# Second expert layer: sharing the gated-hidden split and the output evacuation between the Vector and Scalar engines

A Trainium2 kernel in raw Bass, reviewed for correctness before it was run.

## The reference

~~~python
import numpy as np
import jax
import jax.numpy as jnp
def _softmax(x, axis=-1):
    return jax.nn.softmax(x, axis=axis)
def _gelu(x):
    return jax.nn.gelu(x, approximate=True)
def _silu(x):
    return jax.nn.silu(x)
def _sigmoid(x):
    return jax.nn.sigmoid(x)
def _layernorm(x, axis=-1, eps=1e-05):
    m = jnp.mean(x, axis=axis, keepdims=True)
    v = jnp.var(x, axis=axis, keepdims=True)
    return (x - m) / jnp.sqrt(v + eps)
def _scatter_add(tgt, idx, src, axis=0):
    return tgt.at[idx].add(src)
def _segment_sum(src, seg, n):
    return jax.ops.segment_sum(src, seg, n)
kernel_name = 'mk_seq_postln_d2_jaxref_r8_9ca7a5'
def setup_inputs(seed: int=0):
    np.random.seed(seed)
    _w = jnp.asarray
    def _L0_attn_setup():
        import jax, jax.numpy as jnp
        import numpy as np
        NUM_HEADS = 16
        WINDOW = 32
        LN_EPS = 1e-05
        key = jax.random.key(seed)
        k1, k2, k3 = jax.random.split(key, 3)
        B, L, D = (2, 256, 128)
        x = jax.random.normal(k1, (B, L, D), dtype=jnp.float32)
        w_qkv = jax.random.normal(k2, (3 * D, D), dtype=jnp.float32) * 0.02
        w_out = jax.random.normal(k3, (D, D), dtype=jnp.float32) * 0.02
        gamma = jnp.ones((D,), dtype=jnp.float32)
        beta = jnp.zeros((D,), dtype=jnp.float32)
        return {'x': x, 'w_qkv': w_qkv, 'w_out': w_out, 'gamma': gamma, 'beta': beta}
    _L0_attn_in = _L0_attn_setup()
    def _L0_ffn_setup():
        import jax, jax.numpy as jnp
        import numpy as np
        B, L, D = (4, 64, 128)
        E, TOP_K = (16, 4)
        F = 4 * D
        key = jax.random.key(seed)
        ks = jax.random.split(key, 6)
        scale = 0.02
        return {'x': jax.random.normal(ks[0], (B, L, D), jnp.float32), 'keys': jax.random.normal(ks[1], (E, D), jnp.float32), 'w1': jax.random.normal(ks[2], (E, F, D), jnp.float32) * scale, 'b1': jnp.zeros((E, F), jnp.float32), 'w2': jax.random.normal(ks[3], (E, D, F), jnp.float32) * scale, 'b2': jnp.zeros((E, D), jnp.float32), 'rw': jax.random.normal(ks[4], (E, D), jnp.float32) * scale, 'rb': jnp.zeros((E,), jnp.float32)}
    _L0_ffn_in = _L0_ffn_setup()
    def _L1_attn_setup():
        import jax, jax.numpy as jnp
        import numpy as np
        B, T, D, C = (4, 1024, 128, 64)
        key = jax.random.key(seed)
        k1, k2, k3 = jax.random.split(key, 3)
        out = jax.random.normal(k1, (B, T, D), jnp.float32)
        W_write = jax.random.normal(k2, (D, D), jnp.float32) / np.float32(np.sqrt(D))
        W_read = jax.random.normal(k3, (D, D), jnp.float32) / np.float32(np.sqrt(D))
        decay = jnp.float32(4.6)
        log_alpha = jnp.log(jnp.float32(0.03))
        return {'out': out, 'W_write': W_write, 'W_read': W_read, 'decay': decay, 'log_alpha': log_alpha}
    _L1_attn_in = _L1_attn_setup()
    def _L1_ffn_setup():
        import jax, jax.numpy as jnp
        import numpy as np
        D_MODEL = 128
        HIDDEN = 512
        NUM_EXPERTS = 8
        TOP_K = 2
        DEPTH = 12
        DEPTH_SCALE = 1.0 / np.sqrt(DEPTH)
        key = jax.random.key(seed)
        k_x, k_r, k_g, k_u, k_d = jax.random.split(key, 5)
        s_in = 1.0 / np.sqrt(D_MODEL)
        s_hid = 1.0 / np.sqrt(HIDDEN)
        return {'x': jax.random.normal(k_x, (2, 256, D_MODEL), dtype=jnp.float32), 'Wr': jax.random.normal(k_r, (D_MODEL, NUM_EXPERTS), dtype=jnp.float32) * s_in, 'Wg': jax.random.normal(k_g, (NUM_EXPERTS, D_MODEL, HIDDEN), dtype=jnp.float32) * s_in, 'Wu': jax.random.normal(k_u, (NUM_EXPERTS, D_MODEL, HIDDEN), dtype=jnp.float32) * s_in, 'Wd': jax.random.normal(k_d, (NUM_EXPERTS, HIDDEN, D_MODEL), dtype=jnp.float32) * s_hid}
    _L1_ffn_in = _L1_ffn_setup()
    _d = {'L0_attn_x': _L0_attn_in['x'], 'L0_attn_w_qkv': _L0_attn_in['w_qkv'], 'L0_attn_w_out': _L0_attn_in['w_out'], 'L0_attn_gamma': _L0_attn_in['gamma'], 'L0_attn_beta': _L0_attn_in['beta'], 'L0_ffn_keys': _L0_ffn_in['keys'], 'L0_ffn_w1': _L0_ffn_in['w1'], 'L0_ffn_b1': _L0_ffn_in['b1'], 'L0_ffn_w2': _L0_ffn_in['w2'], 'L0_ffn_b2': _L0_ffn_in['b2'], 'L0_ffn_rw': _L0_ffn_in['rw'], 'L0_ffn_rb': _L0_ffn_in['rb'], 'L1_attn_W_write': _L1_attn_in['W_write'], 'L1_attn_W_read': _L1_attn_in['W_read'], 'L1_attn_decay': _L1_attn_in['decay'], 'L1_attn_log_alpha': _L1_attn_in['log_alpha'], 'L1_ffn_Wr': _L1_ffn_in['Wr'], 'L1_ffn_Wg': _L1_ffn_in['Wg'], 'L1_ffn_Wu': _L1_ffn_in['Wu'], 'L1_ffn_Wd': _L1_ffn_in['Wd']}
    _x0 = _d['L0_attn_x']
    _d['L0_attn_x'] = jax.random.normal(jax.random.fold_in(jax.random.key(seed), 1), (8, 512, 128), dtype=_x0.dtype)
    del _x0
    return _d
def reference(L0_attn_x, L0_attn_w_qkv, L0_attn_w_out, L0_attn_gamma, L0_attn_beta, L0_ffn_keys, L0_ffn_w1, L0_ffn_b1, L0_ffn_w2, L0_ffn_b2, L0_ffn_rw, L0_ffn_rb, L1_attn_W_write, L1_attn_W_read, L1_attn_decay, L1_attn_log_alpha, L1_ffn_Wr, L1_ffn_Wg, L1_ffn_Wu, L1_ffn_Wd):
    def _L0_attn_ref(x, w_qkv, w_out, gamma, beta):
        import jax, jax.numpy as jnp
        import numpy as np
        NUM_HEADS = 16
        WINDOW = 32
        LN_EPS = 1e-05
        B, L, D = x.shape
        H = NUM_HEADS
        HD = D // H
        residual = x
        mu = jnp.mean(x, axis=-1, keepdims=True)
        var = jnp.mean(jnp.square(x - mu), axis=-1, keepdims=True)
        xn = (x - mu) * jax.lax.rsqrt(var + LN_EPS) * gamma + beta
        qkv = jnp.einsum('bld,ed->ble', xn, w_qkv).reshape(B, L, 3, H, HD)
        qkv = jnp.transpose(qkv, (2, 0, 3, 1, 4))
        q, k, v = (qkv[0], qkv[1], qkv[2])
        scores = jnp.einsum('bhqd,bhkd->bhqk', q, k) / jnp.sqrt(jnp.float32(HD))
        idx = jnp.arange(L)
        band = jnp.abs(idx[:, None] - idx[None, :]) <= WINDOW // 2
        scores = jnp.where(band[None, None], scores, -jnp.inf)
        attn = jax.nn.softmax(scores, axis=-1)
        out = jnp.einsum('bhqk,bhkd->bhqd', attn, v)
        out = jnp.transpose(out, (0, 2, 1, 3)).reshape(B, L, D)
        return residual + jnp.einsum('bld,ed->ble', out, w_out)
    def _L0_ffn_ref(x, keys, w1, b1, w2, b2, rw, rb):
        import jax, jax.numpy as jnp
        import numpy as np
        B, L, D = (4, 64, 128)
        E, TOP_K = (16, 4)
        F = 4 * D
        diff = x[:, :, None, :] - keys
        dist2 = jnp.sum(diff * diff, axis=-1)
        logits = -dist2 + jnp.einsum('bld,ed->ble', x, rw) + rb
        topv, topi = jax.lax.top_k(logits, TOP_K)
        w = jax.nn.softmax(topv, axis=-1)
        hidden = jax.nn.gelu(jnp.einsum('bld,efd->blef', x, w1) + b1, approximate=False)
        exp_out = jnp.einsum('blef,edf->bled', hidden, w2) + b2
        sel = jnp.take_along_axis(exp_out, topi[..., None], axis=2)
        fused = jnp.sum(w[..., None] * sel, axis=2)
        return fused
    def _L1_attn_ref(out, W_write, W_read, decay, log_alpha):
        import jax, jax.numpy as jnp
        import numpy as np
        B, T, D, C = (4, 1024, 128, 64)
        Bd, Td, Dd = out.shape
        nC = Td // C
        out32 = out.astype(jnp.float32)
        gamma = jax.nn.sigmoid(decay)
        log_gamma = jnp.log(gamma)
        v = out32 @ W_write.T
        wk = jnp.pad(out32[:, :-1], ((0, 0), (1, 0), (0, 0)))
        rk = out32
        p = jnp.arange(C)
        diffs = jnp.maximum(p[:, None] - 1 - p[None, :], 0)
        causal = (p[:, None] > p[None, :]).astype(jnp.float32)
        M = jnp.exp(diffs * log_gamma) * causal
        dec_inter = gamma ** p
        gw = gamma ** (C - 1 - p)
        gC = gamma ** C
        def chunk(x):
            return x.reshape(Bd, nC, C, Dd).transpose(1, 0, 2, 3)
        rk_c, wk_c, v_c = (chunk(rk), chunk(wk), chunk(v))
        def body(W, xs):
            r, w, vv = xs
            inter = jnp.einsum('bde,bce->bcd', W, r) * dec_inter[None, :, None]
            S = jnp.einsum('bcd,bed->bce', r, w)
            intra = jnp.einsum('bce,bed->bcd', S * M, vv)
            W_new = gC * W + jnp.einsum('bcd,bce->bde', vv * gw[None, :, None], w)
            return (W_new, inter + intra)
        W0 = jnp.zeros((Bd, Dd, Dd), jnp.float32)
        _, reads = jax.lax.scan(body, W0, (rk_c, wk_c, v_c))
        reads = reads.transpose(1, 0, 2, 3).reshape(Bd, Td, Dd)
        alpha = jnp.exp(log_alpha)
        return out + alpha * (reads @ W_read.T).astype(out.dtype)
    def _L1_ffn_ref(x, Wr, Wg, Wu, Wd):
        import jax, jax.numpy as jnp
        import numpy as np
        D_MODEL = 128
        HIDDEN = 512
        NUM_EXPERTS = 8
        TOP_K = 2
        DEPTH = 12
        DEPTH_SCALE = 1.0 / np.sqrt(DEPTH)
        B, T, C = x.shape
        flat_x = x.reshape(-1, C)
        logits = flat_x @ Wr
        top_vals, top_idx = jax.lax.top_k(logits, TOP_K)
        rw = jax.nn.softmax(top_vals.astype(jnp.float32), axis=-1).astype(x.dtype)
        combine = jnp.sum(rw[..., None] * jax.nn.one_hot(top_idx, NUM_EXPERTS, dtype=x.dtype), axis=1)
        g = jnp.einsum('nc,ech->neh', flat_x, Wg)
        u = jnp.einsum('nc,ech->neh', flat_x, Wu)
        h = jax.nn.silu(g) * u
        eo = jnp.einsum('neh,ehc->nec', h, Wd) * DEPTH_SCALE
        out = jnp.einsum('ne,nec->nc', combine, eo)
        return out.reshape(B, T, C)
    x = L0_attn_x
    x = _layernorm(x + _L0_attn_ref(x, L0_attn_w_qkv, L0_attn_w_out, L0_attn_gamma, L0_attn_beta), axis=-1)
    x = _layernorm(x + _L0_ffn_ref(x, L0_ffn_keys, L0_ffn_w1, L0_ffn_b1, L0_ffn_w2, L0_ffn_b2, L0_ffn_rw, L0_ffn_rb), axis=-1)
    x = _layernorm(x + _L1_attn_ref(x, L1_attn_W_write, L1_attn_W_read, L1_attn_decay, L1_attn_log_alpha), axis=-1)
    x = _layernorm(x + _L1_ffn_ref(x, L1_ffn_Wr, L1_ffn_Wg, L1_ffn_Wu, L1_ffn_Wd), axis=-1)
    return x
_drawn_inputs = setup_inputs
def setup_inputs(seed=0):
    import zlib
    import numpy as np
    out = dict(_drawn_inputs(seed))
    spreads = {'L0_attn_gamma': (1.0, 0.6),
     'L0_attn_beta': (0.0, 0.8),
     'L0_ffn_b1': (0.0, 0.271),
     'L0_ffn_b2': (0.0, 0.1),
     'L0_ffn_rb': (0.0, 2.0)}
    factors = {'L0_attn_w_qkv': 5.028, 'L0_attn_w_out': 4.802, 'L0_ffn_rw': 36.12}
    for name, (base, spread) in spreads.items():
        noise = np.random.default_rng([zlib.crc32(name.encode()), seed]).standard_normal(out[name].shape)
        drawn = base * np.exp(spread * noise) if base else spread * noise
        out[name] = jnp.asarray(drawn.astype(out[name].dtype))
    for name, factor in factors.items():
        out[name] = (out[name] * factor).astype(out[name].dtype)
    return out
~~~

## The kernel before

This version passed the check below.

Parts that the change does not touch are left out, as marked.

~~~python
from contextlib import ExitStack
import concourse.bass as bass
from concourse import mybir
F32 = mybir.dt.float32
BF16 = mybir.dt.bfloat16
U32 = mybir.dt.uint32
I32 = mybir.dt.int32
ALU = mybir.AluOpType
ACT = mybir.ActivationFunctionType
AX = mybir.AxisListType.X
P = 128
D = 128
B, L = 8, 512
T = L // P
NT = B * T
H, HD = 16, 8
HALF = 16
G = 4
WIN = [0, 96, 192, 288, 384]
QLO = [0, 112, 208, 304, 400, 512]
NW = len(WIN)
NQ = [QLO[w + 1] - QLO[w] for w in range(NW)]
V1 = HD + 1
EPS = 1e-5
NEG = -1.0e30
TILE = 256
S2 = TILE // P
HID = 512
NC_H = HID // P
CH = 512
E0, K0 = 16, 4
E1, K1 = 8, 2
REGION = B * L + TILE
W_COLS = 2 * E0 * HID + 3 * E1 * HID
CHUNKS = W_COLS // CH
CPB = CHUNKS // B
W1_AT, W2_AT = 0, E0 * HID
WG_AT = 2 * E0 * HID
WU_AT = WG_AT + E1 * HID
WD_AT = WU_AT + E1 * HID
SCALE = float(HD) ** -0.5
DEPTH_SCALE = 12.0 ** -0.5
DVE_STEPS = 26
STACK_BANK = [1, 1, 0, 1, 1, 0, 1, 0]
DVE_STEPS_1 = 21
DVE_STEPS_2 = 4
C_IDENT, C_NEG, C_IOTA, C_BASE, C_NHALF, C_ROW, C_STEP = 0, 128, 130, 146, 162, 166, 167
C_NMAT, C_CAUSAL = 183, 183 + L
C_EVEN = C_CAUSAL + L
C_COLS = C_EVEN + 1
CB_IDENT, CB_TRI, CB_ONES, CB_BAND, CB_SEL = 0, 128, 256, 384, 896
CB_COLS = CB_SEL + H * P
# ... lines 53 to 55 left out
PAIRS = max_tiles(E0, K0) // 2
# ... lines 57 to 75 left out
def program(nc, x_in, w_all, wq_s, wk_s, wv_t, wo_t, gamma, beta, keys_t, rw_t, rb, b1, b2,
            w_write, w_read_t, decay, log_alpha, wr, const, const_b, out, stop=9):
    ctx = ExitStack()
    with ctx:
        scope = ctx
        def sb(name, shape, dt=F32):
            return scope.enter_context(nc.sbuf_tensor(name, shape, dt))
        def pb(name):
            return ctx.enter_context(nc.psum_tensor(name, [P, 512], F32))
        def sem(name):
            return ctx.enter_context(nc.semaphore(name))
# ... lines 87 to 209 left out
        vv = sb("vv", [P, T, D])
        pm = sb("pm", [P, T, L])
        decay_m = sb("decay_m", [P, L])
        ow = sb("ow", [P, 2, T, D])
        scope.close()
        s_bank = [pb("s0"), pb("s1")]
        t_bank = [pb("t0"), pb("t1")]
        avbank = pb("avbank")
        proj = [pb("proj0"), pb("proj1")]
        xbank = pb("xbank")
        av = avbank[:, 0:H * V1].rearrange("p (i t v) -> p i t v", i=G, t=4)
        lg_ps = avbank[:, 192:192 + T * E0].rearrange("p (t e) -> p t e", t=T)
        rk_ps = avbank[:, 320:320 + T * E0].rearrange("p (t e) -> p t e", t=T)
        rt_lg = xbank[:, 64:64 + T * E0].rearrange("p (t e) -> p t e", t=T)
        nm_ps = xbank[0:H, 256:384]
        ao_ps = xbank[:, 384:512]
        rank_ps = xbank[:, 0:T * E0].rearrange("p (t e) -> p t e", t=T)
        xt_bank, h_bank, y_bank = xbank, s_bank + t_bank, [avbank, proj[0]]
        v_bank, ws_bank, r_bank = avbank, t_bank, proj[0]
        tiles = [max_tiles(E0, K0), max_tiles(E1, K1)]
        experts = [E0, E1]
        top = [K0, K1]
        xs = [nc.dram_tensor(f"xs{n}", [experts[n] * REGION, D], F32).ap() for n in range(2)]
        ys = [nc.dram_tensor(f"ys{n}", [(tiles[n] + 2) * TILE, D], F32).ap() for n in range(2)]
        (loaded, loaded_act, loaded_later, hi_done, lo_done, pool_step, dve_step, routes_ready, init_done, var_ready, rstd_ready, v_high, low_even, low_odd,
         xhat_ready, xhat_turned, xn_ready, proj_ready, half_ready, stack_ready, v_ready, v_copied,
         s_ready, max_done, nm_ready, nm_split, st_ready, exp_done, av_ready, ao_ready, ao_turned,
         ao_copied, o_ready, y_ready, var2_ready, rstd2_ready, x1_ready, x1_turned, x1_copied, x1_kept,
         stored, keys_ready, wc_ready, gamma_ready, decay_ready, expd_ready,
         y2_ready, var3_ready, rstd3_ready, x2_ready, x2_turned, x2_copied, vv_ready, vv_copied,
         ws_ready, decayed, reads_ready, y3_ready, comb_done, out_ready, yf_ready, dlog_ready) = [
            sem(n) for n in (
                "loaded loaded_act loaded_later hi_done lo_done pool_step dve_step routes_ready init_done var_ready rstd_ready v_high low_even low_odd "
                "xhat_ready xhat_turned xn_ready proj_ready half_ready stack_ready v_ready v_copied "
                "s_ready max_done nm_ready nm_split st_ready exp_done av_ready ao_ready ao_turned "
                "ao_copied o_ready y_ready var2_ready rstd2_ready x1_ready x1_turned x1_copied x1_kept "
                "stored keys_ready wc_ready gamma_ready decay_ready expd_ready "
                "y2_ready var3_ready rstd3_ready x2_ready x2_turned x2_copied vv_ready vv_copied "
                "ws_ready decayed reads_ready y3_ready comb_done out_ready yf_ready dlog_ready").split()]
        def pair_of(name):
            return [sem(name + "0"), sem(name + "1")]
        (lg_ready, d_ready, e_ready, mask_ready, rank_ready, rank_used, slots_ready, carry_ready, cnt_ready,
         table_ready, table_turned, table_kept, tails_ready, tails_stored, g_turned, xhi_done, xlo_done,
         h_ready, act_done, split_done, yp_ready, y_done, tile_step, rows_ready, slot_settled) = [
            pair_of(n) for n in (
                "lg_ready d_ready e_ready mask_ready rank_ready rank_used slots_ready carry_ready cnt_ready "
                "table_ready table_turned table_kept tails_ready tails_stored g_turned xhi_done xlo_done "
                "h_ready act_done split_done yp_ready y_done tile_step rows_ready slot_settled").split()]
        xg_loaded = [pair_of("xg_loaded0_"), pair_of("xg_loaded1_")]
        y_stored = [pair_of("y_stored0_"), pair_of("y_stored1_")]
        gathered = [pair_of("gathered0_"), pair_of("gathered1_")]
        scattered1 = pair_of("scattered1_")
        o_stored = pair_of("o_stored")
        raw_in = [sem("raw_in0"), sem("raw_in1")]
        scattered = [sem("scattered0"), sem("scattered1")]
        x_tiles = x_in.rearrange("b (t p) d -> p (b t) d", p=P)
        def tile_rounds(j, par):
            return 8 * (j - par)
        def more_pairs(eng, n):
            return eng.value_load(table[0:1, 2 * PAIRS + 2:2 * PAIRS + 3], min_val=B * L * top[n] // (2 * TILE) - 1,
                                  max_val=tiles[n] // 2 - 1)
        def experts_of(eng, n, p, count):
# ... lines 272 to 276 left out
            return values
        def over_tiles(eng, n, tile, ch=None, steps=0, use=True):
            more = more_pairs(eng, n)
            last_tile = 2 * more + 1
            def one(j, par, first, last, e_before, e):
                if ch:
                    ch.base, ch.n = steps * j, 0
# ... lines 284 to 315 left out
        LOADS, LOADS_ACT, LOADS_LATER = 11, 4, 5
# ... lines 317 to 320 left out
        def _(sp):
            for dst, src in [(xres[:, 0:T, :], x_tiles[:, 0:T, :]), (cf[:, 0:C_NMAT], const[:, 0:C_NMAT]),
# ... lines 323 to 326 left out
                             (dec[:, 1:2], log_alpha.to_broadcast([P, 1]))]:
                sp.dma_start(dst, src).then_inc(loaded, 16)
            for dst, src in [(xres[:, T:NT, :], x_tiles[:, T:NT, :]), (wo[:, :], wo_t), (b1_sb[:, :], b1),
                             (wr_sb[:, :], wr), (cf[:, C_NMAT:C_COLS], const[:, C_NMAT:C_COLS])]:
                sp.dma_start(dst, src).then_inc(loaded_later, 16)
            for k in range(2):
                sp.dma_start(w_raw[:, k, :], w_all[:, k * CH:(k + 1) * CH]).then_inc(raw_in[k], 16)
            with sp.Fori(1, CHUNKS // 2) as c:
                for k in range(2):
                    sp.wait_ge(lo_done, 2 * c + k - 1)
                    sp.dma_start(w_raw[:, k, :], w_all[:, bass.ds((2 * c + k) * CH, CH)]).then_inc(raw_in[k], 16)
            if stop == 1:
                sp.wait_ge(x1_kept, B)
# ... lines 340 to 353 left out
            def expert_tiles(n):
                def load(j, par):
                    row = sp.value_load(table[0:1, bass.ds(j, 1)], min_val=0, max_val=experts[n] * REGION - TILE)
                    sp.dma_start(xg[:, par, :, :].rearrange("p s d -> p (s d)"),
                                 xs[n][bass.ds(row, TILE), :].rearrange("(p s) d -> p (s d)", s=S2)
                                 ).then_inc(xg_loaded[n][par], 16)
                def tile(j, par, first, last, e_before, e):
                    if not last:
                        sp.wait_ge(g_turned[n], j + 1)
# ... lines 363 to 371 left out
            sp.wait_ge(x1_ready, B)
            sp.dma_start(b2_sb[:, :, :].rearrange("p e d -> p (e d)"), b2.to_broadcast([P, E0 * D])).then_inc(loaded, 16)
            fill_tails(0)
            expert_tiles(0)
# ... lines 376 to 383 left out
        def _(pool):
# ... lines 385 to 391 left out
            pool.memset(ones_f[:, :], 1.0)
            pool.memset(v2[:, :, :, :, HD:V1], 1.0).then_inc(init_done, 1)
            pool.wait_ge(loaded, 16 * LOADS)
            def rstd_of(b):
                pool.wait_ge(var_ready, b + 1)
                pool.tensor_tensor(rstd[:, :], ve[:, :], nhalf, ALU.pow).then_inc(rstd_ready, 1)
            def low_of(win, w, g):
                pool.wait_ge(exp_done, G * win + g + 1)
                width = 4 * NQ[w]
                pool.tensor_tensor(prob_lo[:, g, 0:width], prob[:, g % 2, 0:width], prob_hi[:, g, 0:width],
                                   ALU.subtract).then_inc(low_odd, 1)
            def body(b, i, par, prev, nxt, nxt2):
                done = 0
# ... lines 405 to 526 left out
        def _(dve):
# ... lines 528 to 531 left out
            dve.scalar_tensor_tensor(out=g_route[:, :], in0=keys_sb[:, 0, :], scalar=2.0, in1=keys_sb[:, 1, :],
                                     op0=ALU.mult, op1=ALU.add)
            dve.wait_ge(routes_ready, 1)
            ch.link(dve.tensor_tensor(c_route[:, :], rb_sb[:, :], rt_lg[:, 0, :], ALU.subtract))
            def stats(src, st, m, v, ready):
                for t in range(T):
                    ins = dve.bn_stats(st[:, t, :], src(t))
# ... lines 539 to 542 left out
                ch.link(ins)
                dve.tensor_scalar(v[:, :], m[:, :, 1], EPS, None, ALU.add).then_inc(ready, 1)
            def prep_stats(b):
                stats(lambda t: xres[:, b * T + t, :], stat, mv, ve, var_ready)
            def prep_xhat(b):
                dve.wait_ge(rstd_ready, b + 1)
                dve.wait_ge(xhat_turned, b)
                for t in range(T):
# ... lines 551 to 553 left out
            def prep_stack(b, par, j):
                dve.wait_ge(half_ready, 2 * G * b + j + 1)
                dst = (qst if j < G else kst)[:, par, j % G, :]
                dve.scalar_tensor_tensor(out=dst, in0=hi16[:, j % 2, :], scalar=neg_low[:, j // G:j // G + 1],
                                         in1=proj[STACK_BANK[j]][:, :], op0=ALU.mult,
                                         op1=ALU.add).then_inc(stack_ready, 1)
            def value_low(b, par):
                for part, (bank, ws) in enumerate(((proj[1], range(0, 4)), (proj[0], range(4, 5)))):
                    dve.wait_ge(v_high, 2 * b + part + 1)
                    for w in ws:
                        at = (w % 4) * P
# ... lines 565 to 572 left out
            def prob_low(win, w, g):
                dve.wait_ge(exp_done, G * win + g + 1)
                width = 4 * NQ[w]
                dve.tensor_tensor(prob_lo[:, g, 0:width], prob[:, g % 2, 0:width], prob_hi[:, g, 0:width],
                                  ALU.subtract).then_inc(low_even, 1)
            def split_max(win):
                dve.wait_ge(nm_ready, win + 1)
                ch.link(dve.tensor_copy(nm_t[0:H, :], nm_ps))
                dve.tensor_tensor(nm_t[32:32 + H, :], nm_ps, nm_t[0:H, :], ALU.subtract).then_inc(nm_split, 1)
            def divide(win, beside=None):
                dve.wait_ge(av_ready, win + 1)
# ... lines 584 to 587 left out
                dve.tensor_tensor(ao[:, :].rearrange("p (t i d) -> p i t d", t=4, i=G), av[:, :, :, 0:HD],
                                  bc(rden[:, :, :], 3, HD), ALU.mult).then_inc(ao_ready, 1)
            def take_logits(n, b):
                dve.wait_ge(lg_ready[n], b + 1)
# ... lines 592 to 595 left out
            def choose(n):
# ... lines 597 to 606 left out
                dve.tensor_tensor(dtop[:, :, 0:k_n], mx8[:, :, 0:k_n], mx8[:, :, 0:1].to_broadcast([P, T, k_n]),
                                  ALU.subtract).then_inc(d_ready[n], 1)
                ch.link(dve.tensor_copy(idf[:, :, 0:k_n], ix8[:, :, 0:k_n]))
            def mark(n):
# ... lines 611 to 616 left out
                with nc.allow_low_precision(reason="the sums are 0 or 1"):
                    dve.tensor_reduce(mk, oh.rearrange("p t k e -> p t e k"), AX.X, ALU.add).then_inc(mask_ready[n], 1)
            def take_ranks(n, b, ranks):
                e_n = experts[n]
                dve.wait_ge(rank_ready[n], b + 1)
                dve.tensor_tensor(r2[:, :, 0:e_n], ranks[:, :, 0:e_n], bc(base_e[:, 0:e_n], 1, T),
                                  ALU.add).then_inc(rank_used[n], 1)
            def weigh(n, b):
                e_n, k_n = experts[n], top[n]
# ... lines 626 to 648 left out
            def tile_table(n):
                e_n = experts[n]
                dve.wait_ge(cnt_ready[n], 1)
                ch.link(dve.tensor_copy(cnt[:, 0:e_n], xbank[:, 0:e_n]))
                dve.tensor_tensor(tails[0:1, 0:e_n], cnt[0:1, 0:e_n], base_e[0:1, 0:e_n], ALU.add).then_inc(tails_ready[n], 1)
                ch.link(dve.tensor_tensor(over[:, 0:e_n, :], cnt[:, 0:e_n].unsqueeze(2).to_broadcast([P, e_n, E0]),
                                          bc(steps, 1, e_n), ALU.is_gt))
# ... lines 656 to 666 left out
                dve.tensor_tensor(tile_e[:, 4:5], tile_e[:, 0:1], tile_e[:, 3:4], ALU.mult)
                dve.tensor_tensor(tile_e[:, 5:6], tile_e[:, 2:3], tile_e[:, 3:4], ALU.mult).then_inc(table_ready[n], 1)
                ch.link(dve.tensor_tensor(shift[:, 0:e_n], ntile_sum[:, 0:e_n], ntile[:, 0:e_n], ALU.subtract))
                ch.link(dve.tensor_scalar(shift[:, 0:e_n], shift[:, 0:e_n], float(TILE), None, ALU.mult))
                ch.link(dve.tensor_tensor(shift[:, 0:e_n], shift[:, 0:e_n], base_e[:, 0:e_n], ALU.subtract))
                dve.wait_ge(table_turned[n], 1)
                in_pairs = xbank[0:1, 0:P].rearrange("o (p two) -> o p two", two=2)
                dve.tensor_copy(quads[0:1, :, 0:2], in_pairs[:, 0:PAIRS, :])
                dve.tensor_copy(quads[0:1, :, 2:4], in_pairs[:, 1:PAIRS + 1, :])
                dve.tensor_copy(table[0:1, 0:2 * PAIRS + 2], xbank[0:1, P:P + 2 * PAIRS + 2])
                dve.tensor_copy(table[0:1, 2 * PAIRS + 2:2 * PAIRS + 3], xbank[0:1, 2 * P:2 * P + 1]).then_inc(table_kept[n], 1)
            def expert_tiles(n):
                ch = Chain(dve, tile_step[n])
                def lo_of(j, par):
                    dve.wait_ge(xhi_done[n], j + 1)
                    dve.tensor_tensor(xt_lo[:, par, :], xt_bank[:, 0:TILE], xt_hi[:, par, :],
                                      ALU.subtract).then_inc(xlo_done[n], 1)
                def split(j, par, half, src):
                    c = slice(2 * half, 2 * half + 2)
                    ch.link(dve.tensor_copy(h_hi[:, par, c, :], src[:, c, :]))
                    dve.tensor_tensor(h_lo[:, par, c, :], src[:, c, :], h_hi[:, par, c, :],
                                      ALU.subtract).then_inc(split_done[n], 1)
                def take_out(j, par, e):
                    dve.wait_ge(yp_ready[n], j + 1)
                    dve.wait_ge(y_stored[n][par], tile_rounds(j, par))
                    src = y_bank[par][:, 0:S2 * D].rearrange("p (s d) -> p s d", s=S2)
                    if n == 0:
                        ins = dve.tensor_tensor(ysb[:, par, :, :], src,
                                                b2_sb[:, bass.ds(e, 1), :].to_broadcast([P, S2, D]), ALU.add)
                    else:
                        ins = dve.tensor_copy(ysb[:, par, :, :], src)
                    ins.then_inc(y_done[n], 1)
                def tile(j, par, first, last, e_before, e):
                    if not last:
                        lo_of(j + 1, 1 - par)
                    for half in range(2):
                        if n == 0:
                            dve.wait_ge(act_done[n], 2 * j + half + 1)
                            split(j, par, half, act_out)
                        else:
                            for c in range(2 * half, 2 * half + 2):
                                dve.wait_ge(act_done[n], NC_H * j + c + 1)
                                ins = dve.tensor_tensor(hid[:, c, :], act_out[:, c, :], h_bank[c][:, TILE:2 * TILE], ALU.mult)
                                ch.link(ins)
                            split(j, par, half, hid)
                    if not first:
                        take_out(j - 1, 1 - par, e_before)
                dve.wait_ge(table_kept[n], 1)
                lo_of(0, 0)
                last_tile, e = over_tiles(dve, n, tile, ch, 2 if n == 0 else 6, use=n == 0)
                take_out(last_tile, 1, e)
            def output_rows(n):
                e_n, m = experts[n], NT * top[n]
                sel_e = choice[:, 0:m, 0:e_n]
                ch.link(dve.tensor_tensor(sel_e, bc(iota_e[:, 0:e_n], 1, m),
                                          bc(eres[n][:, :, :].rearrange("p t k -> p (t k)"), 2, e_n), ALU.is_equal))
                ch.link(dve.tensor_tensor(sel_e, sel_e, bc(shift[:, 0:e_n], 1, m), ALU.mult))
                rows = eres[n][:, :, :].rearrange("p t k -> p (t k)")
                ch.link(dve.tensor_reduce(rows, sel_e, AX.X, ALU.add))
                ch.link(dve.tensor_tensor(rows, rows, sres[n][:, :, :].rearrange("p t k -> p (t k)"), ALU.add))
                dve.tensor_copy(gres[n][:, :, :].rearrange("p t k -> p (t k)"), rows).then_inc(rows_ready[n], 1)
            def combine(n, b, count, par, ks):
                k_n = top[n]
                if 0 in ks:
                    ch.link(dve.tensor_copy(wsel[:, :, 0:k_n], wres[:, bass.ds(b * T, T), 0:k_n]))
                    dve.wait_ge(gathered[n][par], 16 * T * k_n * count)
                for k in ks:
                    for t in range(T):
                        before = xres[:, b * T + t, :] if k == 0 else y[:, t, :]
                        ins = dve.scalar_tensor_tensor(out=y[:, t, :], in0=gat[:, par, t, k, :],
                                                       scalar=wsel[:, t, k:k + 1], in1=before,
                                                       op0=ALU.mult, op1=ALU.add)
                    if k < k_n - 1:
                        ch.link(ins)
                    else:
# ... lines 742 to 756 left out
            def linear_body(b, i, par, nxt, nxt2):
# ... lines 758 to 760 left out
                for e in range(T):
# ... lines 762 to 764 left out
                    dve.tensor_tensor(pm[:, e, 0:L - e * P], ws_bank[e % 2][:, 0:L - e * P],
                                      decay_m[:, 0:L - e * P], ALU.mult).then_inc(decayed, 1)
                more((2, 3))
                if nxt:
                    y_stats()
                dve.wait_ge(reads_ready, b + 1)
                dve.scalar_tensor_tensor(out=y3[:, :, :].rearrange("p t d -> p (t d)"),
                                         in0=x2w[:, :, :].rearrange("p t d -> p (t d)"), scalar=2.0,
                                         in1=r_bank[:, :], op0=ALU.mult, op1=ALU.add).then_inc(y3_ready, 1)
                dve.wait_ge(y3_ready, b + 1)
                stats(lambda t: y3[:, t, :], stat3, mv3, ve3, var3_ready)
# ... lines 776 to 793 left out
            def residual(b):
                dve.wait_ge(o_ready, b + 1)
                dve.scalar_tensor_tensor(out=y[:, :, :].rearrange("p t d -> p (t d)"),
                                         in0=xres[:, bass.ds(b * T, T), :].rearrange("p t d -> p (t d)"), scalar=2.0,
                                         in1=proj[0][:, :], op0=ALU.mult, op1=ALU.add).then_inc(y_ready, 1)
            def residual_stats(b):
                dve.wait_ge(y_ready, b + 1)
# ... lines 801 to 859 left out
            for j in range(2 * G):
                prep_stack(0, 0, j)
                if j == 1:
                    dve.wait_ge(loaded_later, 16 * LOADS_LATER)
                    prep_stats(1)
                if j == 5:
# ... lines 866 to 897 left out
            dve.wait_ge(expd_ready, 1)
            dve.tensor_tensor(decay_m[:, :], decay_m[:, :], causal, ALU.mult).then_inc(decay_ready, 1)
            dve.wait_ge(decay_ready, 1)
            combine(0, 0, 1, 0, range(K0))
# ... lines 902 to 910 left out
        def _(act):
            for dst, src in [(wqs[:, :], wq_s), (wks[:, :], wk_s), (cb[:, :], const_b), (wv[:, :], wv_t)]:
                act.dma_start(dst, src).then_inc(loaded_act, 16)
            act.wait_ge(loaded, 16 * LOADS)
            def prep(b):
                act.wait_ge(xhat_turned, b + 1)
                nc.scalar.activation(xn_t[:, :], proj[0][:, :], ACT.Identity, bias=gb[:, 1:2],
                                     scale=gb[:, 0:1]).then_inc(xn_ready, 1)
            def half(b, j):
                act.wait_ge(proj_ready, 2 * G * b + j + 1)
                nc.scalar.copy(hi16[:, j % 2, :], proj[STACK_BANK[j]][:, :]).then_inc(half_ready, 1)
            def values(b, par):
                act.wait_ge(v_ready, 2 * b + 1)
                for w in range(4):
                    ins = nc.scalar.copy(v2[:, par, w, :, 0:HD],
                                         proj[1][:, w * P:w * P + P].rearrange("p (h d) -> p h d", h=H))
                ins.then_inc(v_high, 1)
                act.wait_ge(v_ready, 2 * b + 2)
                nc.scalar.copy(v2[:, par, 4, :, 0:HD],
                               proj[0][:, 0:P].rearrange("p (h d) -> p h d", h=H)).then_inc(v_high, 1)
            def keep_turned(win, w):
                lo, hi = QLO[w], QLO[w + 1]
                act.wait_ge(ao_turned, win + 1)
                nc.scalar.copy(ao_t[:, lo:hi], ao_ps[:, 0:NQ[w]]).then_inc(ao_copied, 1)
            def probs(win, w, g):
                act.wait_ge(st_ready, G * win + g + 1)
                if g >= 2:
                    act.wait_ge((low_even, low_odd)[g % 2], 2 * win + 1)
                width = 4 * NQ[w]
                nc.scalar.activation(prob[:, g % 2, 0:width], t_bank[g % 2][:, 0:width], ACT.Exp, scale=SCALE)
                nc.scalar.activation(prob_hi[:, g, 0:width], t_bank[g % 2][:, 0:width], ACT.Exp,
                                     scale=SCALE).then_inc(exp_done, 1)
            def copy_x1(b):
                act.wait_ge(x1_turned, b + 1)
                nc.scalar.copy(x1_t, proj[0][:, :]).then_inc(x1_copied, 1)
            def body(b, i, par, prev, nxt, nxt2):
                done = 0
                for w in range(NW):
# ... lines 949 to 963 left out
                    if w == 4 and prev:
                        route(0, b - 1)
                    if w == 1 and nxt:
                        half(b + 1, 2)
                    if w == 2 and nxt:
                        half(b + 1, 4)
                        half(b + 1, 5)
                    if w == 3 and nxt:
                        values(b + 1, 1 - par)
                    for k in range(done, done + (2 if w >= 2 * NW - CPB else 1)):
                        act.wait_ge(raw_in[(par * CPB + k) % 2], 16 * (CPB * i + (par * CPB + k) // 2 + 1))
                        nc.scalar.copy(w_hi[:, bass.ds((b * CPB + k) * CH, CH)],
                                       w_raw[:, (par * CPB + k) % 2, :]).then_inc(hi_done, 1)
                        done = k + 1
            def route(n, b):
                act.wait_ge(d_ready[n], b + 1)
                nc.scalar.activation(etop[:, :, 0:top[n]], dtop[:, :, 0:top[n]], ACT.Exp).then_inc(e_ready[n], 1)
            def expert_tiles(n):
                def hi_of(j, par):
                    act.wait_ge(g_turned[n], j + 1)
                    nc.scalar.copy(xt_hi[:, par, :], xt_bank[:, 0:TILE]).then_inc(xhi_done[n], 1)
                def tile(j, par, first, last, e_before, e):
                    if not last:
                        hi_of(j + 1, 1 - par)
                    act.wait_ge(split_done[n], 2 * j)
                    for c in range(NC_H):
                        if n == 0:
                            if c % 2 == 0:
                                act.wait_ge(h_ready[n], 2 * j + c // 2 + 1)
                            ins = nc.scalar.activation(
                                act_out[:, c, :], h_bank[2 * par + c // 2][:, (c % 2) * TILE:(c % 2 + 1) * TILE],
                                ACT.Gelu, bias=b1_sb[:, bass.ds(e * NC_H + c, 1)])
                            if c % 2 == 1:
                                ins.then_inc(act_done[n], 1)
                        else:
                            act.wait_ge(h_ready[n], NC_H * j + c + 1)
                            nc.scalar.activation(act_out[:, c, :], h_bank[c][:, 0:TILE],
                                                 ACT.Silu).then_inc(act_done[n], 1)
                act.wait_ge(table_kept[n], 1)
                hi_of(0, 0)
                over_tiles(act, n, tile, use=n == 0)
            def keep_x2_turned(b):
                act.wait_ge(x2_turned, b + 1)
                nc.scalar.copy(x2_t[:, 1:L + 1], proj[1][:, :]).then_inc(x2_copied, 1)
            def linear_body(b, i, par, nxt, nxt2):
                act.wait_ge(vv_ready, b + 1)
                nc.scalar.copy(vv[:, :, :].rearrange("p t d -> p (t d)"), v_bank[:, :]).then_inc(vv_copied, 1)
                if nxt:
                    keep_x2_turned(b + 1)
                act.wait_ge(x1_turned, B + b + 1)
                nc.scalar.copy(x1_t, xbank[:, :]).then_inc(x1_copied, 1)
                nc.scalar.copy(xres[:, bass.ds(b * T, T), :], x1w[:, par, :, :]).then_inc(x1_kept, 1)
                route(1, b)
            nc.scalar.activation(dexp[:, :], dec[:, 0:1], ACT.Exp, scale=-1.0).then_inc(gamma_ready, 1)
            nc.scalar.activation(alpha[:, :], dec[:, 1:2], ACT.Exp).then_inc(gamma_ready, 1)
            act.wait_ge(gamma_ready, 2)
            nc.scalar.activation(dlog[:, :], dexp[:, :], ACT.Ln, bias=1.0).then_inc(dlog_ready, 1)
            act.wait_ge(wc_ready, 1)
            nc.scalar.activation(wc[:, :], avbank[:, 0:D], ACT.Identity, scale=alpha[:, 0:1])
            act.wait_ge(init_done, 1)
            prep(0)
            for j in range(2 * G):
                half(0, j)
            values(0, 0)
            over_attention(act, body)
# ... lines 1029 to 1033 left out
            expert_tiles(0)
            act.wait_ge(dlog_ready, 1)
            act.wait_ge(init_done, 2)
            act.wait_ge(loaded_later, 16 * LOADS_LATER)
            nc.scalar.activation(decay_m[:, :], nmat, ACT.Exp, scale=dlog[:, 0:1]).then_inc(expd_ready, 1)
            keep_x2_turned(0)
# ... lines 1040 to 1042 left out
        def _(pe):
            pe.wait_ge(loaded, 16 * LOADS)
            pe.wait_ge(keys_ready, 1)
            pe.wait_ge(init_done, 1)
            pe.matmul(rt_lg[:, 0, :], ones_f[:, :], keys2[:, :], start=True, stop=True).then_inc(routes_ready, 1)
            pe.matmul(avbank[:, 0:D], ww_sb[:, 0, :], ww_sb[:, 1, :], start=True, stop=True).then_inc(wc_ready, 1)
            def turn(b):
# ... lines 1050 to 1053 left out
            def stacks(b, j):
                if j >= 1:
                    pe.wait_ge(stack_ready, 2 * G * b + max(j - 1, 1) + (j == 4))
                src = (wqs if j < G else wks)[:, (j % G) * P:(j % G + 1) * P]
                pe.matmul(proj[STACK_BANK[j]][:, :], src, xn_t[:, :], start=True, stop=True).then_inc(proj_ready, 1)
            def values(b):
                pe.wait_ge(stack_ready, 2 * G * b + 7)
# ... lines 1061 to 1065 left out
                pe.matmul(proj[0][:, 0:P], xn_t[:, WIN[4]:WIN[4] + P], wv[:, :], start=True,
                          stop=True).then_inc(v_ready, 1)
            def scores(win, w, par, g, first=False):
                if not first or g >= 2:
                    pe.wait_ge(max_done, G * win + g - 1)
# ... lines 1071 to 1090 left out
            def weighted(win, w, par, g):
                if g == 0 and not (w == 0 and type(win) is int and win == 0):
                    pe.wait_ge(ao_ready, win)
                pe.wait_ge((low_even, low_odd)[g % 2], 2 * win + g // 2 + 1)
                for t in range(4):
                    hi, lo = (x[:, g, t * NQ[w]:t * NQ[w] + P] for x in (prob_hi, prob_lo))
# ... lines 1097 to 1211 left out
            def expert_tiles(n):
# ... lines 1213 to 1222 left out
                    pe.matmul(dst, w_h, xt_lo[:, par, :], start=False, stop=False)
                    return pe.matmul(dst, w_l, xt_hi[:, par, :], start=False, stop=True)
                def outputs(j, par, e):
                    pe.wait_ge(y_done[n], j)
                    for half in range(2):
                        pe.wait_ge(split_done[n], 2 * j + half + 1)
                        for k in range(S2):
                            dst, rows = y_bank[par][:, k * D:(k + 1) * D], slice(k * P, (k + 1) * P)
                            for c in (2 * half, 2 * half + 1):
                                at = e * HID + ((W2_AT, WD_AT)[n] + c * D)
                                w_h, w_l = w_hi[:, bass.ds(at, D)], w_lo[:, bass.ds(at, D)]
                                for m, (x, w) in enumerate(((h_hi, w_h), (h_hi, w_l), (h_lo, w_h))):
                                    ins = pe.matmul(dst, x[:, par, c, rows], w, start=(c == 0 and m == 0 and k == 0),
                                                    stop=True, skip_group_check=True)
                    ins.then_inc(yp_ready[n], 1)
                def hidden(j, par, e):
                    pe.wait_ge(xlo_done[n], j + 1)
                    for c in range(NC_H):
                        if n == 0:
                            ins = hidden_chunk(h_bank[2 * par + c // 2][:, (c % 2) * TILE:(c % 2 + 1) * TILE], W1_AT, e, c, par)
                            if c % 2 == 1:
                                ins.then_inc(h_ready[n], 1)
                        else:
                            if not (type(j) is int and j == 0):
                                pe.wait_ge(split_done[n], 2 * j - 1 + c // 2)
                            hidden_chunk(h_bank[c][:, 0:TILE], WG_AT, e, c, par)
                            hidden_chunk(h_bank[c][:, TILE:2 * TILE], WU_AT, e, c, par).then_inc(h_ready[n], 1)
                more = more_pairs(pe, n)
                e0, e1 = experts_of(pe, n, 0, 2)
                turn_rows(0, 0)
                turn_rows(1, 1)
                hidden(0, 0, e0)
                turn_rows(2, 0)
                hidden(1, 1, e1)
                with pe.Fori(0, more) as p:
                    e0, e1, e2, e3 = experts_of(pe, n, p, 4)
                    outputs(2 * p, 0, e0)
                    turn_rows(2 * p + 3, 1)
                    hidden(2 * p + 2, 0, e2)
                    outputs(2 * p + 1, 1, e1)
                    turn_rows(2 * p + 4, 0)
                    hidden(2 * p + 3, 1, e3)
                e0, e1 = experts_of(pe, n, more, 2)
                outputs(2 * more, 0, e0)
                outputs(2 * more + 1, 1, e1)
            def turn_x2(b):
                pe.wait_ge(x2_ready, b + 1)
                for t in range(T):
                    ins = pe.transpose(proj[1][:, t * P:(t + 1) * P], x2w[:, t, :], ident)
# ... lines 1272 to 1298 left out
            pe.wait_ge(xn_ready, 1)
            pe.wait_ge(loaded_act, 16 * LOADS_ACT)
            for j in range(2 * G):
                stacks(0, j)
            values(0)
            for g in range(G):
                scores(0, 0, 0, g, first=True)
            pe.wait_ge(loaded_later, 16 * LOADS_LATER)
            over_attention(pe, body)
            last_of = (B * NW - 1, NW - 1, 1)
# ... lines 1309 to 1324 left out
def constants():
# ... lines 1326 to 1345 left out
    cb[:, CB_BAND:CB_BAND + 4 * P] = np.tile(np.where(abs(row[:, None] - row[None, :]) <= HALF, 0, NEG), 4)
# ... lines 1347 to 1351 left out
def kernel(**inputs):
# ... lines 1353 to 1390 left out
    args = [nc.dram_tensor(k, v.shape, mybir.dt.from_np(v.dtype), kind="ExternalInput").ap()
            for k, v in arrays.items()]
    out = nc.dram_tensor("out", (B, L, D), F32, kind="ExternalOutput").ap()
# ... lines 1394 to 1396 left out
~~~

## The change

In the second mixture-of-experts layer the Vector engine did the gate multiply, both halves of the bf16 high/low split and the copy of each output tile out of PSUM. The change leaves the multiply and the low half on the Vector engine and moves the high-half rounding copy and the output copy to the Scalar engine. Two new semaphores, `gated` and `gated_high`, carry the handshake, so the chained self-waits disappear. The Tensor engine may refill each hidden bank as soon as that chunk has been multiplied.

~~~diff
--- before.py
+++ after.py
@@ -230,17 +230,17 @@
         experts = [E0, E1]
         top = [K0, K1]
         xs = [nc.dram_tensor(f"xs{n}", [experts[n] * REGION, D], F32).ap() for n in range(2)]
         ys = [nc.dram_tensor(f"ys{n}", [(tiles[n] + 2) * TILE, D], F32).ap() for n in range(2)]
-        (loaded, loaded_act, loaded_later, hi_done, lo_done, pool_step, dve_step, routes_ready, init_done, var_ready, rstd_ready, v_high, low_even, low_odd,
+        (loaded, loaded_act, loaded_later, hi_done, lo_done, pool_step, dve_step, routes_ready, init_done, var_ready, rstd_ready, v_high, low_even, low_odd, gated, gated_high,
          xhat_ready, xhat_turned, xn_ready, proj_ready, half_ready, stack_ready, v_ready, v_copied,
          s_ready, max_done, nm_ready, nm_split, st_ready, exp_done, av_ready, ao_ready, ao_turned,
          ao_copied, o_ready, y_ready, var2_ready, rstd2_ready, x1_ready, x1_turned, x1_copied, x1_kept,
          stored, keys_ready, wc_ready, gamma_ready, decay_ready, expd_ready,
          y2_ready, var3_ready, rstd3_ready, x2_ready, x2_turned, x2_copied, vv_ready, vv_copied,
          ws_ready, decayed, reads_ready, y3_ready, comb_done, out_ready, yf_ready, dlog_ready) = [
             sem(n) for n in (
-                "loaded loaded_act loaded_later hi_done lo_done pool_step dve_step routes_ready init_done var_ready rstd_ready v_high low_even low_odd "
+                "loaded loaded_act loaded_later hi_done lo_done pool_step dve_step routes_ready init_done var_ready rstd_ready v_high low_even low_odd gated gated_high "
                 "xhat_ready xhat_turned xn_ready proj_ready half_ready stack_ready v_ready v_copied "
                 "s_ready max_done nm_ready nm_split st_ready exp_done av_ready ao_ready ao_turned "
                 "ao_copied o_ready y_ready var2_ready rstd2_ready x1_ready x1_turned x1_copied x1_kept "
                 "stored keys_ready wc_ready gamma_ready decay_ready expd_ready "
@@ -689,33 +689,34 @@
                 def take_out(j, par, e):
                     dve.wait_ge(yp_ready[n], j + 1)
                     dve.wait_ge(y_stored[n][par], tile_rounds(j, par))
                     src = y_bank[par][:, 0:S2 * D].rearrange("p (s d) -> p s d", s=S2)
-                    if n == 0:
-                        ins = dve.tensor_tensor(ysb[:, par, :, :], src,
-                                                b2_sb[:, bass.ds(e, 1), :].to_broadcast([P, S2, D]), ALU.add)
-                    else:
-                        ins = dve.tensor_copy(ysb[:, par, :, :], src)
-                    ins.then_inc(y_done[n], 1)
+                    dve.tensor_tensor(ysb[:, par, :, :], src, b2_sb[:, bass.ds(e, 1), :].to_broadcast([P, S2, D]),
+                                      ALU.add).then_inc(y_done[n], 1)
                 def tile(j, par, first, last, e_before, e):
                     if not last:
                         lo_of(j + 1, 1 - par)
-                    for half in range(2):
-                        if n == 0:
+                    if n == 0:
+                        for half in range(2):
                             dve.wait_ge(act_done[n], 2 * j + half + 1)
                             split(j, par, half, act_out)
-                        else:
-                            for c in range(2 * half, 2 * half + 2):
-                                dve.wait_ge(act_done[n], NC_H * j + c + 1)
-                                ins = dve.tensor_tensor(hid[:, c, :], act_out[:, c, :], h_bank[c][:, TILE:2 * TILE], ALU.mult)
-                                ch.link(ins)
-                            split(j, par, half, hid)
-                    if not first:
+                    else:
+                        for c in range(NC_H):
+                            dve.wait_ge(act_done[n], NC_H * j + c + 1)
+                            dve.tensor_tensor(hid[:, c, :], act_out[:, c, :], h_bank[c][:, TILE:2 * TILE],
+                                              ALU.mult).then_inc(gated, 1)
+                        for half in range(2):
+                            c = slice(2 * half, 2 * half + 2)
+                            dve.wait_ge(gated_high, 2 * j + half + 1)
+                            dve.tensor_tensor(h_lo[:, par, c, :], hid[:, c, :], h_hi[:, par, c, :],
+                                              ALU.subtract).then_inc(split_done[n], 1)
+                    if n == 0 and not first:
                         take_out(j - 1, 1 - par, e_before)
                 dve.wait_ge(table_kept[n], 1)
                 lo_of(0, 0)
-                last_tile, e = over_tiles(dve, n, tile, ch, 2 if n == 0 else 6, use=n == 0)
-                take_out(last_tile, 1, e)
+                last_tile, e = over_tiles(dve, n, tile, ch, 2 if n == 0 else 0, use=n == 0)
+                if n == 0:
+                    take_out(last_tile, 1, e)
             def output_rows(n):
                 e_n, m = experts[n], NT * top[n]
                 sel_e = choice[:, 0:m, 0:e_n]
                 ch.link(dve.tensor_tensor(sel_e, bc(iota_e[:, 0:e_n], 1, m),
@@ -984,9 +985,12 @@
                     nc.scalar.copy(xt_hi[:, par, :], xt_bank[:, 0:TILE]).then_inc(xhi_done[n], 1)
                 def tile(j, par, first, last, e_before, e):
                     if not last:
                         hi_of(j + 1, 1 - par)
-                    act.wait_ge(split_done[n], 2 * j)
+                    if n == 0:
+                        act.wait_ge(split_done[n], 2 * j)
+                    else:
+                        act.wait_ge(gated, NC_H * j)
                     for c in range(NC_H):
                         if n == 0:
                             if c % 2 == 0:
                                 act.wait_ge(h_ready[n], 2 * j + c // 2 + 1)
@@ -998,11 +1002,25 @@
                         else:
                             act.wait_ge(h_ready[n], NC_H * j + c + 1)
                             nc.scalar.activation(act_out[:, c, :], h_bank[c][:, 0:TILE],
                                                  ACT.Silu).then_inc(act_done[n], 1)
+                    if n == 1:
+                        for half in range(2):
+                            c = slice(2 * half, 2 * half + 2)
+                            act.wait_ge(gated, NC_H * j + 2 * half + 2)
+                            nc.scalar.copy(h_hi[:, par, c, :], hid[:, c, :]).then_inc(gated_high, 1)
+                        if not first:
+                            take_out(j - 1, 1 - par)
+                def take_out(j, par):
+                    act.wait_ge(yp_ready[n], j + 1)
+                    act.wait_ge(y_stored[n][par], tile_rounds(j, par))
+                    nc.scalar.copy(ysb[:, par, :, :], y_bank[par][:, 0:S2 * D].rearrange("p (s d) -> p s d", s=S2)
+                                   ).then_inc(y_done[n], 1)
                 act.wait_ge(table_kept[n], 1)
                 hi_of(0, 0)
-                over_tiles(act, n, tile, use=n == 0)
+                last_tile, _ = over_tiles(act, n, tile, use=n == 0)
+                if n == 1:
+                    take_out(last_tile, 1)
             def keep_x2_turned(b):
                 act.wait_ge(x2_turned, b + 1)
                 nc.scalar.copy(x2_t[:, 1:L + 1], proj[1][:, :]).then_inc(x2_copied, 1)
             def linear_body(b, i, par, nxt, nxt2):
@@ -1243,9 +1261,9 @@
                             if c % 2 == 1:
                                 ins.then_inc(h_ready[n], 1)
                         else:
                             if not (type(j) is int and j == 0):
-                                pe.wait_ge(split_done[n], 2 * j - 1 + c // 2)
+                                pe.wait_ge(gated, NC_H * j - NC_H + c + 1)
                             hidden_chunk(h_bank[c][:, 0:TILE], WG_AT, e, c, par)
                             hidden_chunk(h_bank[c][:, TILE:2 * TILE], WU_AT, e, c, par).then_inc(h_ready[n], 1)
                 more = more_pairs(pe, n)
                 e0, e1 = experts_of(pe, n, 0, 2)
~~~

## The check

The check is the build for the chip, then a run in the instruction-level simulator with its race detector on. The run must end, and the outputs must be finite and agree with the reference within bounds. The ways it can end:

A. it passes
B. a data race: two accesses to the same memory (SBUF, PSUM or DRAM) that nothing orders, a PSUM bank conflict among them
C. a semaphore race: a wait that different increments can meet, or an increment or clear that is not ordered with a wait and can change what the wait sees
D. deadlock or hang: instructions wait on each other for ever, whether the build finds the cycle, the simulator stops, or the run times out
E. NaN or inf turns up in an output or on the way
F. wrong values: finite, but they differ from the reference by more than the check allows
G. a read of memory that was never written or still holds another tile's data, or an access out of bounds
H. the build refuses the kernel: no space, an operand or instruction that the hardware rules do not allow, or a check of the builder such as low-precision accumulation
I. the chip stops the program with an error

## The review, before the run

All changes of substance are in the `n == 1` path. The `n == 0` path keeps its instructions and counts.

**Counts per tile j.**
- `gated` rises by 4 on DVE and `gated_high` by 2 on ACT.
- `split_done[1]` rises by 2 on DVE, and `y_done[1]` by 1, now on ACT.
- ACT waits for 4j before writing `act_out`, and for 4j+2 and 4j+4 before the two `h_hi` copies.
- DVE waits for `gated_high` at 2j+1 and 2j+2.
- PE waits for `NC_H * j - NC_H + c + 1`, which is chunk c of tile j-1. At j=1 that is 1 to 4.
- Each of these semaphores has one incrementing engine. DVE makes no `ch.link` call here, so `steps=0` agrees.

**Hidden banks.** ACT reads columns 0:TILE, and DVE reads the rest after `act_done`. PE overwrites `h_bank[c]` only after `gated` for that chunk. `gated` therefore covers both readers, and no two engines meet in a bank. That is the bank rule of the Trainium skill's PSUM page.

**`act_out`.** ACT's rewrite waits for `gated >= 4j`, after all four multiplies of the previous tile. Safe.

**`hid`, write then read.** ACT reads after `gated`. DVE's subtraction follows `gated_high`, which ACT signals only after seeing `gated`. DVE's own write is therefore known complete. The skill's VectorE page says same-engine program order alone would not give that.

**`hid`, reuse.** ACT's read of tile j is closed by the `gated_high` wait before DVE starts tile j+1.

DVE's own read in the `h_lo` subtraction is less tidy. The old `act.wait_ge(split_done[n], 2 * j)` ordered it through ACT, and the new wait on `gated` does not. PE's `hidden(j+1)` precedes `outputs(j)`, so no other semaphore path closes it. Only DVE program order remains, an earlier read before a later write on a strict FIFO engine. The data are safe. The doubt is whether the detector asks for a semaphore here.

**`h_hi` and `h_lo`, two slots.** PE reads slot par in `outputs(j-2)`. ACT's `take_out(j-2)` at the end of tile j-1 waits for `yp_ready >= j-1`, before ACT's copy in tile j. DVE's `h_lo` write follows `gated_high` of tile j and inherits that order. PE waits for `split_done`, which implies that `h_hi` is also complete.

**Output banks and `ysb`.** ACT waits for `yp_ready` and for `y_stored[n][par]` at 8*(j-par), that is 0, 16, 32. PE waits for `y_done >= j` before the next output. The `first` test skips j=0, and the final `take_out(last_tile, 1)` covers the last tile.

**Deadlock.** PE runs `outputs(j-2)`, turn j+1, `hidden(j)`, `outputs(j-1)`.
- ACT in tile j needs turn j+1 and `hidden(j)`, then `outputs(j-1)`.
- `outputs(j-1)` needs the split of tile j-1 and `take_out(j-2)`. Both depend only on ACT's tile j-1.
- DVE issues all four multiplies before waiting for `gated_high`, so ACT's wait for 4j+4 can be met.
- At the tail, `outputs(last)` needs `take_out(last-1)`, which ends ACT's last tile.

**After the loop.** DVE no longer waits for the last outputs before the work that follows `expert_tiles(1)`. The visible writes there include those of `combine`. A fault needs one of them to share storage with `h_hi`, `h_lo` or `ysb`; the allocation is in omitted lines. `combine` waits for the gathers.

**Build and numerics.** `over_tiles` already returned a pair with `use=False`. `take_out` is defined before it is called. Two more semaphores still fit. Shapes match the old copies. Rounding to bf16 on ACT is already used for `xt_hi`, and `h_lo` absorbs the residue. No routing follows this layer.

**Least trusted place:** DVE's reuse of `hid` across tiles, where only in-order execution separates the `h_lo` read from the next multiply.

A 66%, B 20%, C 2%, D 4%, E 1%, F 3%, G 1%, H 2%, I 1%.

Forecast: A.

## The result

The version failed with a data race.

~~~text
RaceCondition: Single-core race (core 0)
WRITE(hid) without proper synchronization with prior op READ(hid) which is DVE instruction #2085, but this WRITE is only synchronized with DVE instructions through #2084.
Prior Instruction I-5293 : DVE TensorTensor wait:S[gated_high]>=1 out=[dt.bfloat16@h_lo_set:[[2048, 128], [1, 512]]] in=[dt.float32@hid_set:[[1024, 128], [1, 512]], dt.bfloat16@h_hi_set:[[2048, 128], [1, 512]]] op=AluOpType.subtract  update:S[split_done1]++1
Current Instruction I-5314 : DVE TensorTensor wait:S[act_done1]>=R[DVE_tmp_5311] out=[dt.float32@hid_set:[[1024, 128], [1, 256]]] in=[dt.float32@act_out_set:[[1024, 128], [1, 256]], dt.float32@s0_set+256:[[512, 128], [1, 256]]] op=AluOpType.mult  update:S[gated]++1
~~~

## The repair

A later version passed the same check. Against the failing version:

~~~diff
--- before.py
+++ after.py
@@ -694,34 +694,37 @@
                                       ALU.add).then_inc(y_done[n], 1)
                 def tile(j, par, first, last, e_before, e):
                     if not last:
                         lo_of(j + 1, 1 - par)
                     if n == 0:
                         for half in range(2):
                             dve.wait_ge(act_done[n], 2 * j + half + 1)
                             split(j, par, half, act_out)
                     else:
+                        dve.wait_ge(split_done[n], 2 * j)
                         for c in range(NC_H):
                             dve.wait_ge(act_done[n], NC_H * j + c + 1)
                             dve.tensor_tensor(hid[:, c, :], act_out[:, c, :], h_bank[c][:, TILE:2 * TILE],
                                               ALU.mult).then_inc(gated, 1)
                         for half in range(2):
                             c = slice(2 * half, 2 * half + 2)
                             dve.wait_ge(gated_high, 2 * j + half + 1)
                             dve.tensor_tensor(h_lo[:, par, c, :], hid[:, c, :], h_hi[:, par, c, :],
                                               ALU.subtract).then_inc(split_done[n], 1)
                     if n == 0 and not first:
                         take_out(j - 1, 1 - par, e_before)
                 dve.wait_ge(table_kept[n], 1)
                 lo_of(0, 0)
                 last_tile, e = over_tiles(dve, n, tile, ch, 2 if n == 0 else 0, use=n == 0)
                 if n == 0:
                     take_out(last_tile, 1, e)
+                else:
+                    dve.wait_ge(split_done[n], 2 * last_tile + 2)
             def output_rows(n):
                 e_n, m = experts[n], NT * top[n]
                 sel_e = choice[:, 0:m, 0:e_n]
                 ch.link(dve.tensor_tensor(sel_e, bc(iota_e[:, 0:e_n], 1, m),
                                           bc(eres[n][:, :, :].rearrange("p t k -> p (t k)"), 2, e_n), ALU.is_equal))
                 ch.link(dve.tensor_tensor(sel_e, sel_e, bc(shift[:, 0:e_n], 1, m), ALU.mult))
                 rows = eres[n][:, :, :].rearrange("p t k -> p (t k)")
                 ch.link(dve.tensor_reduce(rows, sel_e, AX.X, ALU.add))
                 ch.link(dve.tensor_tensor(rows, rows, sres[n][:, :, :].rearrange("p t k -> p (t k)"), ALU.add))
~~~

## Which parts matter

Each of these was run through the same check:

- only the part of the repair at lines 703 to 703 (from `for c in range(NC_H):`) of the failing version: failed with a data race ("RaceCondition: Single-core race (core 0) / WRITE(wsel) without proper synchronization with prior op READ(hid) which is DVE instruction #2329, but this WRITE is only synchronized with DVE instructions through #2328. / Prior Instruction I-5404 : DVE TensorTensor wait:S[gated_high]>=R[DVE_tmp_5401] out=[dt.bfloat16@h_lo_set+1024:[[2048, 128], [1, 512]]] in=[dt.float32@hid_set:[[1024, 128], [1, 512]], dt.bfloat16@h_hi_set+1024:[[2048, 128], [1, 512]]] op=AluOpType.subtract  update:S[split_done1]++1")
- only the part of the repair at lines 719 to 719 (from `def output_rows(n):`) of the failing version: failed with a data race, as before

## Why

The fault is a rewrite of `hid` on the Vector engine that no semaphore orders behind the engine's own earlier read.

**Prior operation.** It is the subtraction `h_lo = hid - h_hi`. Its wait is the literal `gated_high>=1`, and `2 * j + half + 1` equals 1 only for tile 0, half 0. It reads 512 columns of `hid`, which are chunks 0 and 1.

**Current operation.** It is a multiply that writes 256 columns at the start of `hid` and reads `s0_set+256`. That is chunk 0, since `h_bank[0]` is `s_bank[0]`. Its wait value is a register, so the message does not give the tile. In program order the next multiply of chunk 0 after tile 0 is tile 1's.

**The numbers.** In tile 0 the Vector engine issues `lo_of(1)`, four multiplies, then two subtractions. The instruction just before #2085 is thus the multiply of chunk 3, which fits "through #2084". The next tile's multiply waits for `act_done`. ACT raises it only after `act.wait_ge(gated, NC_H * j)`, so at j = 1 all four multiplies of tile 0 are covered, and nothing later.

No other path helps. PE's `hidden(j)` comes after `outputs(j-2)`, which covers subtractions only through tile j-2, and it comes before `outputs(j-1)`. ACT's `take_out(j-2)` at the end of tile j-1 also reaches only tile j-2. Before the change, `act.wait_ge(split_done[n], 2 * j)` covered tile j-1 through ACT, and PE's `pe.wait_ge(split_done[n], 2 * j - 1 + c // 2)` covered the same reads chunk by chunk through `h_ready` and `act_done`. For `n == 1` the change replaced both with waits on `gated`.

**Second opening, at the tail.** The old DVE `take_out(last_tile, 1, e)` waited for `yp_ready`, and PE's `outputs` waits for `split_done`, so the last subtractions were ordered before whatever DVE did next. Moving that copy to ACT removed this too.

**The repair.** Two lines matter:
- `dve.wait_ge(split_done[n], 2 * j)` before the multiplies makes DVE wait for all 2j subtractions of earlier tiles.
- `dve.wait_ge(split_done[n], 2 * last_tile + 2)` does the same after the last tile.

The runs of parts show that both are needed. With only the first, the `hid` report is gone and the next is WRITE(wsel) against READ(hid). That subtraction writes `h_lo_set+1024`, which is slot 1, half 0. By then the loop wait has ordered every earlier tile, so the read belongs to the last tile, which is odd. `wsel` and `hid` evidently share bytes. With only the tail wait the check fails with a data race as before.

These waits are a real order: the later write cannot start until the reads have signalled completion. They can stall DVE on its own `split_done`.

**Left unchanged.** The `gated` wait in PE, the `gated_high` handshake, the ACT copy into `h_hi` and ACT's `take_out` were left alone in the version that passed.

**Not settled.** The trip of the reported multiply, and which statement writes `wsel` in the partial run. The only visible writer is the copy at the head of `combine`. Restoring ACT's old `split_done` wait in place of the loop line should also order the reuse within the loop, but not the tail (not run).

## On a chip

Harm on a chip is unlikely but not excluded by anything shown. The Trainium skill's page "VectorE: DVE Perf Modes" describes each operation as starting only after the pipe of the one before has emptied, though it adds that one which is not held starts earlier. The code puts at least the second subtraction between the reported read and the rewrite. That page's measured same-engine hazards are reads after writes, so the safety of a write after a read is an inference.

## The review in hindsight

The review named the cause but chose another letter. It found that the old `act.wait_ge(split_done[n], 2 * j)` ordered the `hid` read and that the new wait does not. It also showed that `hidden(j+1)` precedes `outputs(j)`, and called the reuse of `hid` its least trusted place.

The step that went wrong is "The data are safe. The doubt is whether the detector asks for a semaphore here." It gave the doubt 20% and let "strict FIFO" stand in for an order. The check was stated as accesses that nothing orders, and the review had just found no semaphore path. The version that passed had such a path, so its pass gave no ground for trusting program order.

The tail was misjudged too. The review wrote that a fault needs a later buffer to share storage with "`h_hi`, `h_lo` or `ysb`", and left out `hid`, which the last subtractions also read. It then closed the point with "`combine` waits for the gathers". In the printed code the copy into `wsel` stands before `dve.wait_ge(gathered[n][par], ...)`, so that wait cannot protect it. That `wsel` shares bytes with `hid` could not be read from the code shown.

The counts and the handshakes between ACT, PE and DVE were traced correctly, and the repair left them untouched.

## What to carry to other kernels

When a wait is replaced by an earlier signal to let work overlap, list every access that the old wait ordered, including an engine's own earlier reads of a buffer it rewrites. In these runs the race detector did not take program order on the Vector engine as an order between a read and a later write. When a final consumer moves to another engine, look at what the first engine does after the loop, because the wait that went with the consumer may also have protected reused storage.
